# A change to a kernel

A Trainium2 kernel in raw Bass. Each change is traced through the code before it is run; then its result is given, and at the end why.

## The inputs

The reference program's inputs, by name, type and shape:

~~~text
x: float32 [32, 112, 512]
ctx_512: float32 [32, 375, 128]
L0_xattn_Wq: float32 [512, 512]
L0_xattn_Wkv_expand: float32 [1024, 128]
L0_xattn_Wout: float32 [512, 512]
L0_ffn_gate_w: float32 [8, 512]
L0_ffn_expert_fc1: float32 [8, 352, 512]
L0_ffn_expert_fc2: float32 [8, 352, 512]
L0_ffn_expert_proj: float32 [8, 512, 352]
L0_ffn_shared_fc1: float32 [1408, 512]
L0_ffn_shared_fc2: float32 [1408, 512]
L0_ffn_shared_proj: float32 [512, 1408]
L0_ffn_shared_gate_w: float32 [1, 512]
~~~

## The kernel

This version passes the check below. Parts that the changes do not touch are left out, as marked.

~~~python
from contextlib import ExitStack
import numpy as np
import concourse.bass as bass
from concourse import mybir
F32 = mybir.dt.float32
F32R = mybir.dt.float32r
BF16 = mybir.dt.bfloat16
I32 = mybir.dt.int32
ALU = mybir.AluOpType
ACT = mybir.ActivationFunctionType
AX = mybir.AxisListType
P = 128
SEQ = 112
C = 512
KC = C // P
HEADS = 16
HD = C // HEADS
LAT = 128
EXPERTS = 8
TB = 4
GT = TB * SEQ
HT = GT // 2
ST = 512
SB = ST // P
FE = 352
F_AT = (0, P, FE - P)
FC = len(F_AT)
ROUND = 9
FS = 1408
SC = FS // P
EPS = 1e-5
MASKED = -1.0e36
SCALE = HD ** -0.5
def at_least(eng, sem, count):
    if isinstance(count, int) and count <= 0:
        return
    eng.wait_ge(sem, count)
TURNS = [((-1, stage, k), 0, bank) for stage, k, bank in
         (("k0", 0, 6), ("k0", 1, 7), ("q0", 0, 5), ("q0", 1, 4))]
for _j in range(TB):
# ... lines 41 to 49 stand in the diff
class Turns:
    def __init__(self, batches):
        self.batches = batches
    def there(self, g, j, lag):
        if j < 0 or lag is None:
            return g == 0
        return 0 <= g * TB + j - lag < self.batches
    def of(self, g, b):
        return [key for key, lag, bank in TURNS if bank == b and self.there(g, key[0], lag)]
    def nth(self, g, j, stage, part=0):
        if stage not in ("k0", "q0") and j < 0:
            g, j = g - 1, j + TB
        b = self.bank(stage, part)
        return sum(len(self.of(i, b)) for i in range(g)) + self.of(g, b).index((j, stage, part)) + 1
    def bank(self, stage, part=0):
        return next(bank for key, _, bank in TURNS if key[1:] == (stage, part))
def build_program(nc, x, xT, ctxT, wq, wkv, wout, gates, w_experts, w_shared, out):
    NB = x.shape[0]
    NG = NB // TB
    NTOK = NB * SEQ
    TILES = (2 * NTOK + EXPERTS * (P - 1)) // P
    ROUNDS = TILES // ROUND
    PAIRS, SINGLES = 4 * ROUNDS, ROUNDS
    LIST = -(-NTOK // (2 * P)) * 2 * P
    STEPS = LIST // (2 * P)
    SLOTS = EXPERTS * LIST
    NS = NTOK // ST
    assert NB % TB == 0 and NG >= 6 and NTOK % ST == 0 and NS >= 4
    assert 2 * PAIRS + SINGLES == TILES and SINGLES == EXPERTS - 1 and TILES < P
    WJ = 2 * KC * FE + FC * C
    WS = (2 * KC + 4) * P
    ctx = ExitStack()
    with ctx:
        def sem(name):
            return ctx.enter_context(nc.semaphore(name))
        def keep(name, shape, dt=F32):
# ... lines 86 to 92 left out
        psum = ctx.enter_context(nc.psum_tensor("psum", [P, 8, 512], F32))
        def bank(b, rows=P, cols=512):
            return psum[0:rows, b, 0:cols]
# ... lines 96 to 125 left out
        mv1, mv2 = sa("mv1", [SEQ, 2, 2]), sa("mv2", [SEQ, 2, 2])
        rs1, rs2 = sa("rs1", [SEQ, 2, 2]), sa("rs2", [SEQ, 2, 2])
        smax = sa("smax", [SEQ, 4, 4])
        minus_max = sa("minus_max", [SEQ, 4, 4])
        x1 = sa("x1", [SEQ, 2, C])
        xn2 = sa("xn2", [SEQ, 2, C])
        xn2T = sa("xn2T", [P, 2, KC, SEQ])
        logits = sa("logits", [SEQ, TB, EXPERTS + 1])
        rt = {n: sa("rt_" + n, [SEQ, TB, EXPERTS]) for n in
              ("z", "e", "p", "eq", "w", "one1", "one2", "rest", "rank", "pick")}
# ... lines 136 to 214 left out
        names = (
            "w_hi_made w_split gates_loaded consts_made consts_copied lists_zeroed "
            "ctx_loaded ctx_hi_made ctx_split "
            "mean_step wq_centred xT_split stats1 rstd1_made stats2 rstd2_made xn2_ready "
# ... lines 219 to 222 left out
        S = {n: sem(n) for n in names}
# ... lines 224 to 228 left out
        xn2_stored = [sem(f"xn2_stored{i}") for i in range(2)]
# ... lines 230 to 250 left out
        h1_filled, h1_emptied, h2_filled, h2_emptied = [sem(n) for n in ("h1_filled", "h1_emptied", "h2_filled", "h2_emptied")]
# ... lines 252 to 339 left out
            with eng.Fori(2, NS - 1) as g:
                body(g)
            body(NS - 1)
        def first_chunk(g, j):
            return (g - NG) * TB + j if isinstance(g, int) and g >= NG else None
        def is_late(g, n=1):
            return isinstance(g, int) and g >= NG - n
        TAIL_CHUNKS = range(2 * TB, SC)
        TABLE_STEPS = 1 + 5 + EXPERTS - 1 + 5 + 18 + 1
        HALVES = ((0, 1), (2, 3))
        turns = Turns(NB)
        nth, there = turns.nth, turns.there
        WEIGHTS = [(wkv, wkv_raw[:, :], wkv_hi[:, :], wkv_lo[:, :])]
        for n, (w, hi, lo) in enumerate(((wq, wq_hi, wq_lo), (wout, wout_hi, wout_lo))):
            WEIGHTS.append((w, wj_raw[:, n * KC * C:(n + 1) * KC * C],
                            hi[:, :, :].rearrange("p k n -> p (k n)"), lo[:, :, :].rearrange("p k n -> p (k n)")))
        wq_raw = wj_raw[:, 0:KC * C].rearrange("p (k n) -> p k n", k=KC)
        SPLITS = [(0, *WEIGHTS[0][1:])]
        for i in range(2):
            half = slice(i * C // 2, (i + 1) * C // 2)
            SPLITS.append((1, wq_raw[:, :, half], wq_hi[:, :, half], wq_lo[:, :, half]))
        SPLITS.append((2, *WEIGHTS[2][1:]))
        def wait_filled(eng, g, j, stage, part=0):
            eng.wait_ge(filled[turns.bank(stage, part)], nth(g, j, stage, part))
        def wait_emptied(eng, g, j, stage, part=0):
            eng.wait_ge(emptied[turns.bank(stage, part)], nth(g, j, stage, part))
        def groups(body):
            for g in range(NG + 2):
                body(g)
        def is_last(n):
            return isinstance(n, int) and n == NG
        def route_of(n):
            return route_last if is_last(n) else route
        def slots_of(n):
            return slots_last if is_last(n) else slots_i
        def routes(g):
            return not isinstance(g, int) or g >= 2
        def settled(eng):
            eng.sem_inc(S["waits_over"], 1)
        def is_first(g):
            return isinstance(g, int) and g == 0
        def half_of(j):
            return (HT, GT) if j < 2 else (0, HT)
        def halves_split(g, j):
            return 2 * g + (2 if j < 2 else 3)
        def keys_ready(eng, g, j, m):
            if j == 0 and is_first(g):
                wait_emptied(eng, 0, -1, "k0", m // 2)
            else:
                wait_emptied(eng, g, j - 2 + m // 2, "k")
        def queries_ready(eng, g, j, m):
            if not is_first(g):
                wait_emptied(eng, g - 1, m, "q")
            elif j == 0:
                wait_emptied(eng, 0, -1, "q0", m // 2)
            else:
                wait_emptied(eng, 0, m // 2, "q0", 2 + m // 2)
        def before(g, n):
# ... lines 398 to 406 left out
        def _(sp):
# ... lines 408 to 437 left out
            def tail_loads(g, j):
                if g == NG and j == 0:
# ... lines 440 to 443 left out
            def body(g):
                for j in range(TB):
                    t = g * TB + j
                    if isinstance(g, int) and g == NG - 2:
# ... lines 448 to 455 left out
                    if j == 1 and before(g, NG - 1):
                        sp.wait_ge(S["ctx_split"], 2 * g + 2)
                        sp.dma_start(ctx_in[:, :], ctxT[bass.ds(g + 1, 1)].rearrange("a p n -> (a p) n")).then_inc(S["ctx_loaded"], 16)
                    if there(g, j, 2):
                        wait_emptied(sp, g, j, "proj")
                        sp.dma_start(x1_rows[bass.ds(t - 2, 1)].rearrange("a s c -> (a s) c"),
                                     x1[:, j % 2, :]).then_inc(x1_stored[j % 2], 16)
# ... lines 463 to 465 left out
                    if there(g, j, 3):
                        sp.wait_ge(S["xn2_ready"], t - 2)
                        sp.dma_start(normed_rows[bass.ds(t - 3, 1)].rearrange("a s c -> (a s) c"),
                                     xn2[:, (j + 1) % 2, :]).then_inc(xn2_stored[(j + 1) % 2], 16)
                        wait_emptied(sp, g, j, "normT")
                        sp.dma_start(normedT_cols[bass.ds(t - 3, 1)].rearrange("a p k s -> (a p) k s"),
                                     xn2T[:, (j + 1) % 2, :, :]).then_inc(xn2T_stored[(j + 1) % 2], 16)
                    if isinstance(g, int) and g >= NG:
# ... lines 474 to 485 left out
            def expert_of(q, m):
                settled(sp)
# ... lines 488 to 496 left out
            wait_emptied(sp, NG, 1, "proj")
            load_fc(0, 0)
            for i in range(2):
                sp.wait_ge(x1_stored[i], 16 * NB // 2)
                sp.wait_ge(xn2_stored[i], 16 * NB // 2)
                sp.wait_ge(xn2T_stored[i], 16 * NB // 2)
            sp.wait_ge(S["route_stored"], 16 * NG)
# ... lines 504 to 507 left out
            sp.wait_ge(S["lists_stored"], 16 * 2 * TB * NG)
# ... lines 509 to 513 left out
            def load_ids(q, k):
# ... lines 515 to 519 left out
                settled(sp)
# ... lines 521 to 632 left out
        def _(pe):
# ... lines 634 to 640 left out
            def take(g, j, stage, part=0):
                count = nth(g, j, stage, part) - 1
                b = turns.bank(stage, part)
                at_least(pe, emptied[b], count)
                return b
# ... lines 646 to 663 left out
            def first_front():
# ... lines 665 to 667 left out
                for i in range(2):
                    keys(take(0, -1, "k0", i), HALVES[i], 0, HT)
                pe.wait_ge(S["xT_split"], 2)
                for i in range(2):
                    pe.wait_ge(S["w_split"], 2 + i)
                    queries(take(0, -1, "q0", i), 0, HALVES[i], 0, HT)
            def next_front(g, j):
                at, to = half_of(j)
                if is_first(g) and j < 2:
                    pe.wait_ge(S["xT_split"], TB)
                    queries(take(0, j, "q0", 2 + j), 0, HALVES[j], HT, GT)
                if there(g, j, -TB):
                    pe.wait_ge(S["xT_split"], TB * (g + 2))
                    queries(take(g, j, "q"), g + 1, (j,), 0, GT)
                if there(g, j, -2):
                    pe.wait_ge(S["ctx_split"], halves_split(g, j))
                    keys(take(g, j, "k"), HALVES[j % 2], at, to)
            def hidden0(c):
                pe.wait_ge(S["fc0_split"], c + 1)
                if c == 0:
                    pe.wait_ge(S["n0_split"], KC)
                    wait_emptied(pe, NG, 0, "sumT")
                    wait_emptied(pe, NG, 0, "outT")
                for half, (b, filled_0, emptied_0) in enumerate(((5, h1_filled, h1_emptied), (7, h2_filled, h2_emptied))):
                    at_least(pe, emptied_0, c)
                    pairs = []
                    for k in range(KC):
                        cols = slice((half * KC + k) * P, (half * KC + k + 1) * P)
                        pairs.append(((fc0_hi[c % 2][:, cols], fc0_lo[c % 2][:, cols]), (n0_hi[:, k, :], n0_lo[:, k, :])))
                    product(bank(b), pairs).then_inc(filled_0, 1)
            def project0(c):
                pe.wait_ge(S["hs0_split"], c + 1)
                pe.wait_ge(S["pj0_split"], c + 1)
                if c == 0:
                    pe.wait_ge(S["exp_done"], 2 * NB)
                w_hi, w_lo = pj0_hi[:, c % 3, :], pj0_lo[:, c % 3, :]
                for j in range(SB):
                    tok = slice(j * P, (j + 1) * P)
                    a_hi, a_lo = hs0_hi[:, c % 2, tok], hs0_lo[:, c % 2, tok]
                    for q, (u, v) in enumerate(((a_hi, w_hi), (a_hi, w_lo), (a_lo, w_hi))):
                        mm = pe.matmul(bank(j), u, v, start=(c == 0 and q == 0), stop=(c == SC - 1 and q == 2))
                mm.then_inc(S["proj0_done"], 1)
            def ranks(g, j):
                if isinstance(g, int) and g == 2:
                    pe.wait_ge(S["consts_made"], 11)
                pe.wait_ge(S["choice_ready"], g - 1)
                b = take(g, j, "rank")
                pe.matmul(bank(b, SEQ, TB * EXPERTS), before_f[:, :], rt["pick"][:, :, :].rearrange("p b e -> p (b e)"), start=True, stop=False)
                pe.matmul(bank(b, SEQ, TB * EXPERTS), ones_f[:, 0:SEQ], chosen[:, 0:TB, :].rearrange("p b e -> p (b e)"),
                          start=False, stop=True).then_inc(filled[b], 1)
            def step(g, j):
                t = g * TB + j
                tok = slice(j * SEQ, (j + 1) * SEQ)
                if there(g, j, 0):
                    b = take(g, j, "value")
                    product(bank(b, SEQ), [((ctx_hi[:, tok], ctx_lo[:, tok]), (wkv_hi[:, C:2 * C], wkv_lo[:, C:2 * C]))]).then_inc(filled[b], 1)
                if there(g, j, 0):
                    for i in range(2):
                        if not (is_first(g) and j == 0):
                            pe.wait_ge(S["exp_done"], 2 * (t - 1) + i + 1)
                        elif i == 0:
                            pe.wait_ge(S["consts_copied"], 2)
                        settled(pe)
                        for b in range(4):
                            for r in HALVES[i]:
                                rows = slice(r * HD, (r + 1) * HD)
                                at, to = b * HD, min((b + 1) * HD, SEQ)
                                pe.matmul(psum[at:to, r, 0:TB * SEQ], ident_r[rows, r * HD:r * HD + to - at], mask_r[rows, b, :],
                                          start=True, stop=False)
                    for m in range(KC):
                        if j == 0 or (is_first(g) and j == 2 and m % 2 == 0):
                            queries_ready(pe, g, j, m)
                        if j % 2 == 0 and m % 2 == 0:
                            keys_ready(pe, g, j, m)
                        for r in range(4):
                            rows = slice(r * HD, (r + 1) * HD)
                            mm = pe.matmul(psum[0:SEQ, r, m * SEQ:(m + 1) * SEQ], qT[g % 2][rows, m, tok], kT[rows, m, tok],
                                           start=False, stop=(m == KC - 1))
                    mm.then_inc(S["scores_done"], 1)
                if there(g, j, 1):
                    pe.wait_ge(S["exp_done"], 2 * t)
                    for i in range(4):
                        b = take(g, j, "probsT", i)
# ... lines 751 to 754 left out
                if there(g, j, 1):
                    pe.wait_ge(S["rinv_spread"], t)
                    b = take(g, j, "sumT")
# ... lines 758 to 761 left out
                if there(g, j, 1):
                    wait_emptied(pe, g, j - 1, "value")
                    b = take(g, j, "outT")
# ... lines 765 to 771 left out
                def normT():
                    if there(g, j, 3):
                        pe.wait_ge(S["xn2_ready"], t - 2)
                        b = take(g, j, "normT")
                        for k in range(KC):
                            mm = pe.transpose(psum[:, b, k * SEQ:(k + 1) * SEQ], xn2[:, (j + 1) % 2, k * P:(k + 1) * P], ident[0:SEQ, 0:SEQ])
                        mm.then_inc(filled[b], 1)
                def proj():
                    if there(g, j, 2):
# ... lines 781 to 783 left out
                        b = take(g, j, "proj")
                        product(bank(b, SEQ), [((aT_hi[:, j % 2, k, :], aT_lo[:, j % 2, k, :]), (wout_hi[:, k, :], wout_lo[:, k, :]))
                                               for k in range(KC)]).then_inc(filled[b], 1)
                for part in ((proj, normT) if is_late(g, 0) else (normT, proj)):
                    part()
                if is_late(g, -1) and j == 2:
                    ranks(g, j)
                    wait_emptied(pe, NG, 2, "router")
# ... lines 792 to 794 left out
                if there(g, j, 3):
                    if is_first(g):
                        pe.wait_ge(S["gates_loaded"], 16)
                    wait_emptied(pe, g, j, "normT")
                    b = take(g, j, "router")
# ... lines 800 to 850 left out
                mm.then_inc(S["hT_done"], 1)
            def project(q, k):
                w, b = weights_of(k), k % 3
                if first_of(k):
                    n, m = q + k // ROUND, (4 if k % ROUND == 8 else k % ROUND // 2)
                    pe.wait_ge(S["wc_split"], pj_nth(n, m))
                pe.wait_ge(S["hT_split"], tile(q, k) + 1)
                if isinstance(q, int) and tile(q, k) == 0:
                    pe.wait_ge(S["base0_added"], SB)
                elif not (isinstance(q, int) and tile(q, k) == 1):
                    pe.wait_ge(S["y_emptied"], tile(q, k) - 1)
                pairs = []
                for i in range(FC):
                    cols = slice(2 * KC * FE + i * C, 2 * KC * FE + (i + 1) * C)
                    pairs.append(((hT_hi[b][:, i, :], hT_lo[b][:, i, :]), (wj_hi[w][:, cols], wj_lo[w][:, cols])))
                product(bank(Y_BANKS[k % ROUND]), pairs).then_inc(S["y_done"], 1)
            def slot(q, k):
                if is_tile(q, k):
                    hidden(q, k)
                if is_tile(q, k - 1):
                    rows_up(q, k - 1)
                if is_tile(q, k + 2):
                    tokens(q, k + 2)
                if is_tile(q, k - 2):
                    project(q, k - 2)
            def body(q):
                for k in range(ROUND):
                    slot(q, k)
            pe.wait_ge(S["table_ready"], 1)
            wait_emptied(pe, NG + 1, 2, "rank")
            pe.wait_ge(h1_emptied, SC)
            pe.wait_ge(h2_emptied, SC)
            tokens(0, 0)
            project0(SC - 1)
            tokens(0, 1)
            rounds(pe, body)
            for k in range(ROUND, ROUND + 2):
                slot(ROUNDS - 1, k)
            pe.wait_ge(S["y_done"], TILES)
            pe.sem_inc(S["phase_c_done"], 1)
            def hidden_s(g, i):
                if is_opening(g):
                    pe.wait_ge(S["ws_split"], i + 1)
                if i == 0:
                    pe.wait_ge(S["nT_split"], KC * g)
                for c in range(2):
                    b = 4 + 2 * (i % 2) + c
                    at_least(pe, emptied_b[b], nth_b(g, i) - 1)
                    pairs = []
                    for k in range(KC):
                        cols = slice((c * KC + k) * P, (c * KC + k + 1) * P)
                        pairs.append(((ws_hi[i][:, cols], ws_lo[i][:, cols]), (nT_hi[:, k, :], nT_lo[:, k, :])))
                    product(bank(b), pairs).then_inc(filled_b[b], 1)
            def project_s(g, i):
                pe.wait_ge(S["hs_split"], SC * (g - 1) + i + 1)
                if i == 0:
                    if is_opening(g):
                        pe.wait_ge(S["y_emptied"], TILES)
                    else:
# ... lines 910 to 927 left out
        def _(act):
# ... lines 929 to 939 left out
            def evacuate(g, j, stage, part, dst, ms, at, to):
                b = turns.bank(stage, part)
# ... lines 942 to 977 left out
            def body(g):
                if is_first(g):
                    first_front()
                for j in range(TB):
                    t = g * TB + j
                    def rinv_to_rows():
                        b = turns.bank("sumT")
# ... lines 985 to 988 left out
                    if there(g, j, 0):
                        b = turns.bank("value")
                        wait_filled(act, g, j, "value")
                        act.activation(v_sb[:, j % 2, :], bank(b, SEQ), ACT.Copy).then_inc(emptied[b], 1)
                    if there(g, j, 1):
                        for i in range(4):
                            b = turns.bank("probsT", i)
# ... lines 996 to 1016 left out
                    if isinstance(g, int) and g == NG - 2:
# ... lines 1018 to 1033 left out
                    if isinstance(g, int) and g >= NG:
                        if g == NG and j == 0:
# ... lines 1036 to 1120 left out
        def _(pool):
# ... lines 1122 to 1130 left out
            def late_consts():
# ... lines 1132 to 1137 left out
                pool.iota(token_last[:, :], pattern=[[SEQ, TB]], base=(NG - 1) * GT, channel_multiplier=1).then_inc(S["consts_made"], 1)
# ... lines 1139 to 1148 left out
            def inverse_root(mv, rs, slot, stats_sem, made_sem, n, times=1.0):
                at_least(pool, S[made_sem], 2 * n - 2)
                pool.wait_ge(S[stats_sem], n)
                settled(pool)
                pool.tensor_scalar(rs[:, slot, 0:1], mv[:, slot, 1:2], EPS, times, ALU.add, ALU.mult).then_inc(S[made_sem], 1)
                pool.wait_ge(S[made_sem], 2 * n - 1)
                pool.tensor_tensor(rs[:, slot, 1:2], rs[:, slot, 0:1], neg_half[:, :], ALU.pow).then_inc(S[made_sem], 1)
            def split_context(n, g, half):
# ... lines 1157 to 1160 left out
                settled(pool)
                pool.tensor_scalar(ctx_hi[:, at:to], ctx_in[:, at:to], 1.0, 0.0, ALU.mult, ALU.add).then_inc(S["ctx_hi_made"], 1)
                pool.wait_ge(S["ctx_hi_made"], n)
                pool.tensor_tensor(ctx_lo[:, at:to], ctx_in[:, at:to], ctx_hi[:, at:to].bitcast(F32), ALU.subtract).then_inc(S["ctx_split"], 1)
            def scatter(n, items):
                pool.wait_ge(S["slots_ready"], n)
                settled(pool)
                for c, b in items:
                    pool.indirect_dma_start(out=lists_dram, out_offset=bass.IndirectOffsetOnAxis(ap=slots_of(n)[:, c, b:b + 1], axis=0),
                                            in_=(token_last if is_last(n) else token_id)[:, b:b + 1], in_offset=None).then_inc(S["lists_stored"], 16)
            ITEMS = [(c, b) for c in range(2) for b in range(TB)]
            def move_ids(n):
                pool.wait_ge(S["lists_stored"], 16 * 2 * TB * n)
                settled(pool)
                pool.tensor_scalar(token_id[:, :], token_id[:, :], float(GT), 1.0, ALU.add, ALU.mult).then_inc(S["ids_moved"], 1)
                pool.wait_ge(S["ids_moved"], n)
            def scaled_root(t):
                inverse_root(mv1, rs1, t % 2, "stats1", "rstd1_made", t + 1, SCALE ** -2)
            split_context(1, 0, 0)
            mask_consts()
            scaled_root(0)
            late_consts()
            def body(g):
                for j in range(TB):
                    t = g * TB + j
                    if there(g, j, 1):
                        if there(g, j, 2):
                            wait_filled(pool, g, j - 1, "sumT")
# ... lines 1189 to 1203 stand in the diff
                        split_context(2 * g + 3, g + 1, 0)
                    if there(g, j, -1):
                        scaled_root(t + 1)
                    if routes(g - 1) and before(g, NG + 1):
                        if j == 0:
                            if isinstance(g, int) and g == 3:
                                pool.wait_ge(S["lists_zeroed"], 16)
                            else:
# ... lines 1212 to 1217 stand in the diff
                    scatter(g - 1, ITEMS)
            groups(body)
            pool.sem_inc(S["phase_a_done"], 1)
            pool.wait_ge(S["phase_a_done"], 4)
            def fc_high(q, m):
                b = buffer_of(m)
                pool.wait_ge(w_fc_loaded[b], 16 * loads(q, m))
                if is_round(q, 0) and m in (1, 4):
                    pool.wait_ge(S["proj0_done"], SC)
                else:
                    pool.wait_ge(S["h2_done"], last_tile(*user_before(q, m)) + 1)
                settled(pool)
                pool.tensor_scalar(wj_hi[b][:, FC_COLS], wj_raws[b][:, FC_COLS], 1.0, 0.0, ALU.mult, ALU.add).then_inc(S["wc_hi_made"], 1)
            def pj_high(q, m):
                b = buffer_of(m)
                pool.wait_ge(w_pj_loaded[b], 16 * loads(q, m))
                if not (is_round(q, 0) and m in (0, 1, 4)):
                    pool.wait_ge(S["y_done"], last_tile(*user_before(q, m)) + 1)
                settled(pool)
                pool.tensor_scalar(wj_hi[b][:, PJ_COLS], wj_raws[b][:, PJ_COLS], 1.0, 0.0, ALU.mult, ALU.add).then_inc(S["wc_hi_made"], 1)
            def gather(q, k):
                b, nth = turn(q, k)
                if not (isinstance(q, int) and tile(q, k) < 3):
                    pool.wait_ge(S["xT_done"], tile(q, k) - 2)
                pool.wait_ge(ids_loaded[b], 16 * nth)
                settled(pool)
                pool.indirect_dma_start(out=xg[b][:, :], out_offset=None, in_=normed_dram,
# ... lines 1245 to 1259 left out
            def shared_body(g):
                for b in range(SB):
                    at_least(pool, S["routed_added"], 2 * (SB * g + b - 1))
                    pool.wait_ge(S["slot_b_made"], g + 1)
                    settled(pool)
# ... lines 1265 to 1269 left out
        def _(dve):
            CONSTS = 2 + 4 * EXPERTS + 1 + 2 * STEPS + 1
            def stats(src, stat, mv, slot, raw_sem, done_sem, n):
# ... lines 1273 to 1275 left out
                settled(dve)
# ... lines 1277 to 1281 left out
            def centre(half):
                cols = slice(half * C // 2, (half + 1) * C // 2)
                dve.wait_ge(S["mean_step"], 2)
                dve.tensor_tensor(wq_raw[:, :, cols], wq_raw[:, :, cols], bank(0)[:, cols].unsqueeze(1).to_broadcast([P, KC, C // 2]),
                                  ALU.subtract).then_inc(S["wq_centred"], 1)
            def weights_lo(n):
                _, raw, hi, lo = SPLITS[n]
                dve.wait_ge(S["w_hi_made"], n + 1)
                dve.tensor_tensor(lo, raw, hi.bitcast(F32), ALU.subtract).then_inc(S["w_split"], 1)
            def x_lo(t):
                cols = slice(t % TB * SEQ, (t % TB + 1) * SEQ)
                dve.wait_ge(S["xT_hi_made"], t + 1)
                dve.tensor_tensor(xT_lo[t // TB % 2][:, :, cols], xT_raw[:, t % TB, :, :],
                                  xT_hi[t // TB % 2][:, :, cols].bitcast(F32), ALU.subtract).then_inc(S["xT_split"], 1)
# ... lines 1296 to 1314 left out
            weights_lo(0)
            centre(0)
            centre(1)
            weights_lo(1)
            weights_lo(2)
            mask_copies()
            stats1(0)
            x_lo(2)
            x_lo(3)
            weights_lo(3)
            for t in range(TB, 2 * TB):
                x_lo(t)
            SLOT_STEPS = 6
            def rows_copy(g, j):
                t = g * TB + j
                if there(g, j, 3):
                    if there(g, j, 5):
                        wait_filled(dve, g, j - 2, "router")
                        dve.wait_ge(xn2T_stored[(j + 1) % 2], 16 * (2 * g + (j - 3) // 2))
                    b = turns.bank("normT")
                    wait_filled(dve, g, j, "normT")
                    dve.tensor_copy(xn2T[:, (j + 1) % 2, :, :].rearrange("p k s -> p (k s)"), bank(b, P, GT)).then_inc(emptied[b], 1)
            def logits_out(g, j):
                if there(g, j, 3):
                    at_least(dve, S["router_z"], 2 * (g - 1) if j < 3 else 2 * g)
                    b = turns.bank("router")
                    wait_filled(dve, g, j, "router")
                    dve.tensor_copy(logits[:, (j + 1) % TB, :], bank(b, SEQ, EXPERTS + 1)).then_inc(emptied[b], 1)
                if j == 2 and routes(g):
                    b = turns.bank("rank")
                    wait_filled(dve, g, j, "rank")
                    at_least(dve, S["slot_step"], (g - 2) * SLOT_STEPS)
                    dve.tensor_tensor(rt["rank"][:, :, :], bank(b, SEQ, TB * EXPERTS).rearrange("s (b e) -> s b e", b=TB),
                                      list_at[0:SEQ, :, :], ALU.add).then_inc(emptied[b], 1)
            def choices(g, j):
                if j == 0 and routes(g):
                    choose(g - 1, 0)
                if j == 1 and routes(g):
                    choose(g - 1, 1)
                if j == TB - 1 and routes(g):
                    place(g - 1)
            def n0_low(k):
                dve.wait_ge(S["n0_hi_made"], k + 1)
                dve.tensor_tensor(n0_lo[:, k, :], n0_in[k % 2], n0_hi[:, k, :].bitcast(F32), ALU.subtract).then_inc(S["n0_split"], 1)
            def step(g, j):
                t = g * TB + j
                if there(g, j, 1):
                    dve.wait_ge(S["exp_done"], 2 * t)
                    if there(g, j, 2):
                        dve.wait_ge(S["rinv_spread"], t - 1)
                    dve.reciprocal(rinv[:, :], rsum[:, (j + 1) % 2, :]).then_inc(S["rinv_made"], 1)
                if there(g, j, 0):
                    dve.wait_ge(S["rstd1_made"], 2 * (t + 1))
                    dve.wait_ge(S["scores_done"], t + 1)
                    for i in range(2):
                        scores = psum[0:SEQ, 2 * i:2 * i + 2, 0:GT].rearrange("s r (m k) -> s r m k", m=4)
                        dve.tensor_reduce(smax[:, 2 * i:2 * i + 2, :], scores, AX.X, ALU.max).then_inc(S["smax_made"], 1)
                        dve.wait_ge(S["smax_made"], 2 * t + i + 1)
                        dve.tensor_scalar(minus_max[:, 2 * i:2 * i + 2, :], smax[:, 2 * i:2 * i + 2, :], rs1[:, j % 2, 1:2], -1.0, ALU.mult, ALU.mult).then_inc(S["max_made"], 1)
                if is_late(g) and (g == NG - 1 or (g == NG and j == 0)):
# ... lines 1375 to 1379 left out
                if is_late(g) and g == NG - 1 and j == 0:
# ... lines 1381 to 1387 left out
                if there(g, j, 1):
                    at_least(dve, S["attnT_split"], t - 1)
                    b = turns.bank("outT")
                    wait_emptied(dve, g, j, "sumT")
                    wait_filled(dve, g, j, "outT")
                    dve.tensor_tensor(attnT[:, :], bank(b, P, GT), rinvT[:, :], ALU.mult).then_inc(emptied[b], 1)
                if there(g, j, 2):
# ... lines 1395 to 1397 left out
                    at_least(dve, S["xn2_ready"], t - 3)
                    b = turns.bank("proj")
                    wait_filled(dve, g, j, "proj")
                    dve.tensor_tensor(x1[:, j % 2, :], bank(b, SEQ), x_res[:, j % 2, :], ALU.add).then_inc(emptied[b], 1)
# ... lines 1402 to 1405 left out
                if there(g, j, 2):
                    wait_emptied(dve, g, j, "proj")
                    stats(x1[:, j % 2, :], stat2, mv2, j % 2, "stat2_raw", "stats2", t - 1)
                if there(g, j, 1):
                    dve.wait_ge(S["attnT_hi_made"], t)
                    hi = aT_hi[:, (j + 1) % 2, :, :].rearrange("p k s -> p (k s)")
                    dve.tensor_tensor(aT_lo[:, (j + 1) % 2, :, :].rearrange("p k s -> p (k s)"), attnT[:, :],
                                      hi.bitcast(F32), ALU.subtract).then_inc(S["attnT_split"], 1)
# ... lines 1414 to 1425 left out
            def route_z(g):
# ... lines 1427 to 1429 left out
                dve.tensor_tensor(rt["z"][:, :, :], logits[:, :, 0:EXPERTS], spread(rt1["m"][:, :]), ALU.subtract).then_inc(S["router_z"], 1)
                dve.tensor_copy(rt1["g"][:, :], logits[:, :, EXPERTS]).then_inc(S["router_z"], 1)
            CHOICE_STEPS = (10, 11)
            def choose(n, half):
# ... lines 1434 to 1438 left out
                at_least(dve, S["choice_ready"], n - 1)
                dve.wait_ge(S["router_exp"], 2 * n)
                if not (isinstance(n, int) and n == 1) and not is_last(n):
                    dve.wait_ge(S["route_stored"], 16 * (n - 1))
                link(dve.tensor_reduce(rt1["s"][:, :], rt["e"][:, :, :], AX.X, ALU.add))
                link(dve.reciprocal(rt1["r"][:, :], rt1["s"][:, :]))
                link(dve.tensor_tensor(rt["p"][:, :, :], rt["e"][:, :, :], spread(rt1["r"][:, :]), ALU.mult))
                link(dve.tensor_scalar(rt1["g2"][:, :], rt1["ge"][:, :], 1.0, None, ALU.add))
                link(dve.reciprocal(route_of(n)[:, :, 2], rt1["g2"][:, :]))
                choice(n, link, 0, rt["p"], rt["one1"])
                assert count[0] == CHOICE_STEPS[0], count
            def choice(n, link, c, left, one):
                route = route_of(n)
                link(dve.tensor_reduce(route[:, :, c], left[:, :, :], AX.X, ALU.max))
                link(dve.tensor_tensor(rt["eq"][:, :, :], left[:, :, :], spread(route[:, :, c]), ALU.is_equal))
                link(dve.tensor_tensor(rt["w"][:, :, :], rt["eq"][:, :, :], prefer[0:SEQ, :, :], ALU.mult))
                link(dve.tensor_reduce(route[:, :, 5 + c], rt["w"][:, :, :], AX.X, ALU.max))
                link(dve.tensor_tensor(one[:, :, :], prefer[0:SEQ, :, :], spread(route[:, :, 5 + c]), ALU.is_equal))
            def choose_second(n, link):
                link(dve.scalar_tensor_tensor(rt["rest"][:, :, :], rt["one1"][:, :, :], -2.0, rt["p"][:, :, :], ALU.mult, ALU.add))
                choice(n, link, 1, rt["rest"], rt["one2"])
                if isinstance(n, int) and n == 1:
                    dve.wait_ge(S["consts_copied"], CONSTS)
                link(dve.tensor_tensor(rt["pick"][:, :, :], rt["one1"][:, :, :], rt["one2"][:, :, :], ALU.add))
                link(dve.tensor_copy(chosen[:, 0, :], chosen[:, TB, :]))
                for b in range(TB - 1):
                    link(dve.tensor_tensor(chosen[:, b + 1, :], chosen[:, b, :], rt["pick"][:, b, :], ALU.add))
                dve.tensor_tensor(chosen[:, TB, :], chosen[:, TB - 1, :], rt["pick"][:, TB - 1, :], ALU.add).then_inc(S["choice_ready"], 1)
            def place(n):
                link, count = chain("slot_step", (n - 1) * SLOT_STEPS)
                wait_emptied(dve, n + 1, 2, "rank")
                if not (isinstance(n, int) and n == 1) and not is_last(n):
                    dve.wait_ge(S["lists_stored"], 16 * 2 * TB * (n - 1))
                for c, one in enumerate((rt["one1"], rt["one2"])):
                    link(dve.tensor_tensor(rt["eq"][:, :, :], rt["rank"][:, :, :], one[:, :, :], ALU.mult))
                    link(dve.tensor_reduce(route_of(n)[:, :, 3 + c], rt["eq"][:, :, :], AX.X, ALU.add))
                    link(dve.tensor_copy(slots_of(n)[:, c, :], route_of(n)[:, :, 3 + c]))
                assert count[0] == SLOT_STEPS
                dve.sem_inc(S["slots_ready"], 1)
            table_chain = chain("table_step", 1)
            def table_first():
                dve.wait_ge(S["table_step"], 1)
                link, _ = table_chain
                link(dve.tensor_copy(jb["total"][:, :], bank(6, P, EXPERTS)))
                link(dve.tensor_tensor(over[:, :, :, :].rearrange("p e h c -> p e (h c)"), jb["total"][:, :].unsqueeze(2).to_broadcast([P, EXPERTS, 2 * STEPS]),
                                       steps_f[:, :, :, :].rearrange("p e h c -> p e (h c)"), ALU.is_gt))
                link(dve.tensor_reduce(counts[:, :, :], over[:, :, :, :], AX.X, ALU.add))
                link(dve.tensor_tensor(counts[:, :, 0], counts[:, :, 0], counts[:, :, 1], ALU.subtract))
                link(dve.tensor_copy(ends[:, :, :], counts[:, :, :]))
                for e in range(1, EXPERTS):
                    link(dve.tensor_tensor(ends[:, e, :], ends[:, e - 1, :], counts[:, e, :], ALU.add))
                link(dve.tensor_tensor(jb["begin"][:, :], ends[:, :, 1], counts[:, :, 1], ALU.subtract))
                link(dve.tensor_scalar(jb["begin2"][:, :], jb["begin"][:, :], 2.0, None, ALU.mult))
                link(dve.tensor_scalar(jb["end2"][:, :], ends[:, :, 1], 2.0, None, ALU.mult))
                link(dve.tensor_scalar(spilled[:, :], jb["end2"][:, EXPERTS - 1:EXPERTS], -2.0 * PAIRS, 0.0, ALU.add, ALU.max))
                link(dve.tensor_scalar(jb["at"][:, :], ends[:, :, 0], spilled[:, 0:1], 2.0 * PAIRS - 1, ALU.add, ALU.add))
            def table_second():
                link, count = table_chain
                link(dve.tensor_scalar(jb["late"][:, :], jb["at"][:, :], float(TILES), None, ALU.is_ge))
                link(dve.tensor_tensor(jb["tile"][:, :], jb["end2"][:, :], jb["at"][:, :], ALU.subtract))
                link(dve.tensor_tensor(jb["tile"][:, :], jb["tile"][:, :], jb["late"][:, :], ALU.mult))
                link(dve.tensor_tensor(jb["at"][:, :], jb["at"][:, :], jb["tile"][:, :], ALU.add))
                link(dve.scalar_tensor_tensor(jb["odd_at"][:, :], jb["at"][:, :], 1.0, counts[:, :, 0], ALU.add, ALU.mult))
                link(dve.tensor_tensor(jb["from_pair"][:, :], expert_at[:, :], jb["begin2"][:, :], ALU.subtract))
                link(dve.scalar_tensor_tensor(jb["from_odd"][:, :], counts[:, :, 1], 2.0, expert_at[:, :], ALU.mult, ALU.add))
                link(dve.tensor_scalar(jb["pair"][:, :], jb["begin2"][:, :], tile_no[:, 0:1], None, ALU.is_lt))
                link(dve.tensor_scalar(jb["odd"][:, :], jb["end2"][:, :], tile_no[:, 0:1], None, ALU.is_lt))
                link(dve.tensor_tensor(jb["pair"][:, :], jb["pair"][:, :], jb["odd"][:, :], ALU.subtract))
                link(dve.tensor_scalar(jb["odd"][:, :], jb["odd_at"][:, :], tile_no[:, 0:1], None, ALU.is_equal))
                link(dve.scalar_tensor_tensor(jb["tile"][:, :], jb["from_pair"][:, :], tile_no[:, 1:2], jb["pair"][:, :], ALU.add, ALU.mult))
                link(dve.tensor_tensor(jb["from_odd"][:, :], jb["from_odd"][:, :], jb["odd"][:, :], ALU.mult))
# ... lines 1510 to 1512 left out
                link(dve.tensor_tensor(jb["pair"][:, :], jb["pair"][:, :], expert_no[:, :], ALU.mult))
                link(dve.tensor_reduce(tile_cols[:, 0:1], jb["pair"][:, :], AX.X, ALU.add))
                assert count[0] == TABLE_STEPS - 2, count
                dve.scalar_tensor_tensor(moved[:, :], jb["begin"][:, :], 2.0 * P, list_at[:, 0, :], ALU.mult, ALU.subtract).then_inc(S["place_step"], 1)
                dve.scalar_tensor_tensor(last_from[:, :], counts[:, :, 1], 2.0 * P, list_at[:, 0, :], ALU.mult, ALU.add).then_inc(S["place_step"], 1)
                dve.tensor_tensor(jb["at"][:, :], jb["at"][:, :], jb["end2"][:, :], ALU.subtract).then_inc(S["place_step"], 1)
                dve.wait_ge(S["place_step"], 3)
                dve.tensor_scalar(last_by[:, :], jb["at"][:, :], float(P), None, ALU.mult).then_inc(S["place_step"], 1)
# ... lines 1521 to 1525 left out
            def fc0_low(c):
                dve.wait_ge(S["fc0_hi_made"], c + 1)
                dve.tensor_tensor(fc0_lo[c % 2], w0_raw[c % 2][:, 0:2 * KC * P], fc0_hi[c % 2].bitcast(F32), ALU.subtract).then_inc(S["fc0_split"], 1)
            def pj0_low(c):
                dve.wait_ge(S["pj0_hi_made"], c + 1)
                dve.tensor_tensor(pj0_lo[:, c % 3, :], w0_raw[c % 2][:, 2 * KC * P:WS], pj0_hi[:, c % 3, :].bitcast(F32),
                                  ALU.subtract).then_inc(S["pj0_split"], 1)
            def chunk0(c, g=None, j=None):
                if g == NG + 1 and j == 2:
# ... lines 1535 to 1541 left out
                if g is not None and not (g == NG + 1 and j == 2):
# ... lines 1543 to 1546 left out
                dve.tensor_tensor(h_0[:, :], bank(7), silu_0[:, :], ALU.mult).then_inc(h2_emptied, 1)
                if g == NG and j == 2:
                    route_z(g)
                dve.wait_ge(S["hs0_hi_made"], c + 1)
                dve.tensor_tensor(hs0_lo[:, c % 2, :], h_0[:, :], hs0_hi[:, c % 2, :].bitcast(F32), ALU.subtract).then_inc(S["hs0_split"], 1)
            def body(g):
                for j in range(TB):
# ... lines 1554 to 1558 left out
                    if isinstance(g, int) and g >= NG:
                        if g == NG and j == 0:
                            pj0_low(0)
                        chunk0(first_chunk(g, j), g, j)
                        if g == NG + 1 and j == 3:
                            table_second()
            groups(body)
            def tokens_lo(q, k):
# ... lines 1567 to 1569 left out
                dve.tensor_tensor(flat[0], bank(XT_BANK), flat[1].bitcast(F32), ALU.subtract).then_inc(S["gT_split"], 1)
            def h_of(q, k):
# ... lines 1572 to 1575 left out
                dve.tensor_tensor(h_c[:, :], bank(H2_BANK, P, FE), silu_c[:, :], ALU.mult).then_inc(S["h_made"], 1)
            def rows_lo(q, k):
# ... lines 1578 to 1580 left out
                dve.tensor_tensor(flat[0], bank(HT_BANK, P, FC * P), flat[1].bitcast(F32), ALU.subtract).then_inc(S["hT_split"], 1)
            def fc_low(q, m):
                b = buffer_of(m)
                dve.wait_ge(S["wc_hi_made"], fc_nth(q, m))
                dve.tensor_tensor(wj_lo[b][:, FC_COLS], wj_raws[b][:, FC_COLS], wj_hi[b][:, FC_COLS].bitcast(F32), ALU.subtract).then_inc(S["wc_split"], 1)
            def pj_low(q, m):
                b = buffer_of(m)
                dve.wait_ge(S["wc_hi_made"], pj_nth(q, m))
                dve.tensor_tensor(wj_lo[b][:, PJ_COLS], wj_raws[b][:, PJ_COLS], wj_hi[b][:, PJ_COLS].bitcast(F32), ALU.subtract).then_inc(S["wc_split"], 1)
            def split_ws_lo(i):
                raw = wj_raw[:, (i % 2) * WS:(i % 2 + 1) * WS]
                dve.wait_ge(S["ws_hi_made"], i + 1)
                dve.tensor_tensor(ws_lo[i], raw, ws_hi[i].bitcast(F32), ALU.subtract).then_inc(S["ws_split"], 1)
            def split_nT_lo(g):
                for k in range(KC):
                    dve.wait_ge(S["nT_hi_made"], KC * (g - 1) + k + 1)
                    dve.tensor_tensor(nT_lo[:, k, :], nT_in[:, k, :], nT_hi[:, k, :].bitcast(F32), ALU.subtract).then_inc(S["nT_split"], 1)
# ... lines 1598 to 1621 left out
            for b in range(SB):
                dve.scalar_tensor_tensor(base0[:, b, :], bank(b), route_b0[:, b, 2:3], base0[:, b, :],
                                         ALU.mult, ALU.add).then_inc(S["base0_added"], 1)
# ... lines 1625 to 1629 left out
            def place_routed(g):
# ... lines 1631 to 1640 left out
                link(dve.tensor_tensor(far[:, :, :, :], far[:, :, :, :], of_expert(last_by), ALU.mult))
                link(dve.tensor_tensor(far[:, :, :, :], far[:, :, :, :], of_expert(moved), ALU.add))
                link(dve.tensor_tensor(far[:, :, :, :], far[:, :, :, :], hit[:, :, :, :], ALU.mult))
# ... lines 1644 to 1647 left out
            def add_routed(g, b):
                dve.wait_ge(S["base_loaded"], 16 * (g + 1))
                dve.wait_ge(routed_loaded[b % 2], 32 * (2 * g + b // 2 + 1))
                for c in range(2):
                    dve.scalar_tensor_tensor(base[:, b, :], routed[:, b % 2, c, :], route_b[:, b, c:c + 1], base[:, b, :],
                                             ALU.mult, ALU.add).then_inc(S["routed_added"], 1)
                    dve.wait_ge(S["routed_added"], 2 * (SB * g + b) + c + 1)
            def shared_body(g):
                for i in range(SC):
# ... lines 1657 to 1662 left out
                    dve.tensor_tensor(h_s[:, :], bank(b), silu_s[:, :], ALU.mult).then_inc(emptied_b[b], 1)
                    dve.wait_ge(S["hs_hi_made"], SC * (g - 1) + i + 1)
                    dve.tensor_tensor(hs_lo[:, i % 2, :], h_s[:, :], hs_hi[:, i % 2, :].bitcast(F32), ALU.subtract).then_inc(S["hs_split"], 1)
# ... lines 1666 to 1684 left out
                for b in range(SB):
# ... lines 1686 to 1689 left out
                    dve.scalar_tensor_tensor(base[:, b, :], bank(b), route_b[:, b, 2:3], base[:, b, :],
                                             ALU.mult, ALU.add).then_inc(S["shared_added"], 1)
# ... lines 1692 to 1735 left out
~~~

## The check

Each version is built for the chip and then run in the instruction-level simulator with its race detector on. The run must end, and the outputs must be finite and agree with the reference within bounds. A version can fail by a data race, a semaphore race, a deadlock, NaN or inf, wrong values, a read of memory that it has not written, or a refusal by the build. The simulator fills memory that was never written with NaN and refuses most reads of bytes that still belong to an earlier tile. The race detector takes semaphore waits and drains, with what follows from them, as order. Queue order serves between TensorE's matmuls and transposes, except in the row-tile case below; on another engine it does not order a compute instruction's write after an earlier compute instruction's read, whatever the distance. It also counts as data races, when nothing orders them, two engines on one PSUM bank and 32-partition quadrant, reads included; two matmuls from different row tiles of one tiling mode into one bank and quadrant; and two Pool instructions in which different Q7 cores both read or both write the same 16 partitions, the cores being counted from each operand's start partition. A wait on an engine's compute instruction covers its earlier compute instructions. Most reads of SBUF or PSUM bytes last written under another tensor's name are refused, padding included.

## Change 1, to the kernel above

~~~diff
--- before.py
+++ after.py
@@ -41,9 +41,8 @@
     TURNS += [((_j, "value", 0), 0, 4)]
     TURNS += [((_j, "probsT", k), 1, (7, 5, 4, 6)[k]) for k in range(4)]
     TURNS += [((_j, "sumT", 0), 1, 5), ((_j, "outT", 0), 1, 7),
+              *([((_j, "rank", 0), 2 * TB, 7)] if _j == 2 else []),
               ((_j, "normT", 0), 3, 6), ((_j, "proj", 0), 2, 4), ((_j, "router", 0), 3, 6)]
-    if _j == 2:
-        TURNS += [((_j, "rank", 0), 2 * TB, 4)]
     if _j < 2:
         TURNS += [((_j, "q0", 2 + _j), None, 6)]
     TURNS += [((_j, "q", 0), -TB, 5), ((_j, "k", 0), -2, 7)]
@@ -1189,15 +1188,6 @@
                         pool.wait_ge(S["rinv_made"], t)
                         settled(pool)
                         pool.tensor_copy(rinv_wide[:, :, :], rinv[:, :].unsqueeze(2).to_broadcast([SEQ, HEADS, HD])).then_inc(S["rinv_spread"], 1)
-                    if there(g, j, 3):
-                        inverse_root(mv2, rs2, (j + 1) % 2, "stats2", "rstd2_made", t - 2)
-                        if there(g, j, 5):
-                            wait_filled(pool, g, j - 2, "normT")
-                            pool.wait_ge(xn2_stored[(j + 1) % 2], 16 * (2 * g + (j - 3) // 2))
-                        pool.wait_ge(S["rstd2_made"], 2 * (t - 2))
-                        settled(pool)
-                        pool.tensor_scalar(xn2[:, (j + 1) % 2, :], x1[:, (j + 1) % 2, :], mv2[:, (j + 1) % 2, 0:1], rs2[:, (j + 1) % 2, 1:2],
-                                           ALU.subtract, ALU.mult).then_inc(S["xn2_ready"], 1)
                     if j == 0 and before(g, NG):
                         split_context(2 * g + 2, g, 1)
                     if j == 2 and before(g, NG - 1):
@@ -1212,6 +1202,15 @@
                                 move_ids(g - 3)
                         if j < 3:
                             scatter(g - 2, ITEMS[3 * j:3 * j + 3])
+                    if there(g, j, 2):
+                        inverse_root(mv2, rs2, j % 2, "stats2", "rstd2_made", t - 1)
+                        if there(g, j, 4):
+                            wait_filled(pool, g, j - 1, "normT")
+                            pool.wait_ge(xn2_stored[j % 2], 16 * ((t - 2) // 2))
+                        pool.wait_ge(S["rstd2_made"], 2 * (t - 1))
+                        settled(pool)
+                        pool.tensor_scalar(xn2[:, j % 2, :], x1[:, j % 2, :], mv2[:, j % 2, 0:1], rs2[:, j % 2, 1:2],
+                                           ALU.subtract, ALU.mult).then_inc(S["xn2_ready"], 1)
                 if isinstance(g, int) and g >= NG:
                     if g == NG:
                         move_ids(g - 2)
~~~

### Trace

1. The hunks in order.
   - TURNS: the key `(2, "rank", 0)` with lag `2 * TB` moves from bank 4 (after `proj`) to bank 7 (after `outT`). This changes `filled`/`emptied` counts on banks 4 and 7, and the bank used by `ranks`, `logits_out` and `place`.
   - Pool, removed block: at step t it produced `xn2` for batch t-3, after the `rinv_spread` copy.
   - Pool, added block: at the end of step t it produces `xn2` for batch t-2. It touches `mv2`, `rs2`, `x1`, `xn2`, and waits on `stats2`, `rstd2_made`, `filled` of `normT`, and `xn2_stored`.

2. Added block, indices. First trip is g=0, j=2, t=2: `inverse_root(mv2, rs2, j % 2, "stats2", "rstd2_made", t - 1)` has slot 0, n=1. DVE's `stats(x1[:, j % 2, :], stat2, mv2, j % 2, ..., t - 1)` runs at the same t with the same slot and count. At t=9 both give slot 1, count 8. The last trip is t=NB+1, count NB. `groups` unrolls in Python, so every g is an integer. Operands and engine are unchanged in kind, all in SBUF. The indices close.

3. Does the overwrite of `xn2[:, j % 2]` wait for its old readers? Batch t-2 replaces batch t-4.
   - PE transposes batch t-4 at step t-1, and `wait_filled(pool, g, j - 1, "normT")` names that turn. For j=0, `nth` maps j=-1 to (g-1, 3). The guard `there(g, j, 4)` first holds at t=4, when `normT` at t=3 exists.
   - The store of batch t-4 is number (t-4)//2 + 1 = (t-2)//2 on semaphore `xn2_stored[t % 2]`. The wait is `16 * ((t - 2) // 2)`; at t=4 this is 16, at t=5 it is 16 on the other semaphore. The two waits together close both readers.

4. Are `rs2`, `mv2` and `x1` safe? The `pow` into `rs2[:, slot, 1:2]` follows `at_least(pool, S[made_sem], 2 * n - 2)`. That waits on the previous batch's `pow`, issued after the `xn2` instruction of two batches ago, so that read is covered. DVE rewrites `x1` and `mv2` behind `at_least(dve, S["xn2_ready"], t - 3)`, which is batch t-4, the previous occupant. Closed.

5. Does the earlier place of the block create a cycle? Relative to other Pool work, `xn2` of batch t-3 now runs at the end of step t-1, just ahead of `rinv_spread` for step t. It needs `stats2` >= t-2, from DVE step t-1, which needs `proj` of PE step t-1. DVE step t-1 waits only for `rinv_spread` >= t-2, `rstd1_made` >= 2t (from `scaled_root` in Pool step t-2) and `xn2_ready` >= t-4. All are earlier in Pool order. The printed lines show no cycle.

6. Rank on bank 7, middle groups. The bank's j=2 turns are `probsT` 0, `outT`, `rank`, `k`. `take(g, j, "k")` now waits until `rank` is emptied, so `ranks` must be issued before `next_front` for that step. The call of `ranks` for g <= NG is in lines left out. DVE empties the rank in `logits_out`; formerly `value` of (g, 3) on bank 4 waited for that same emptying before the scores of (g, 3), so DVE did not need those scores first. No deadlock is shown, and none is ruled out by the unseen call order.

7. Who else uses bank 7 in the late groups? `hidden0` writes it: `((5, h1_filled, h1_emptied), (7, h2_filled, h2_emptied))`. On c=0 it waits for `wait_emptied(pe, NG, 0, "sumT")` and `wait_emptied(pe, NG, 0, "outT")`. After that it waits only for `at_least(pe, emptied_0, c)`, that is `h2_emptied` >= c. DVE reads it in `chunk0`: `dve.tensor_tensor(h_0[:, :], bank(7), silu_0[:, :], ALU.mult).then_inc(h2_emptied, 1)`. `first_chunk` gives chunk 2 at (NG, 2) and chunk 6 at (NG+1, 2), so these chunks are live at both steps.

8. Does `rank` exist there? `there(g, 2, 8)` at g=NG gives NB+2-8 = NB-6, in range; at g=NG+1 it gives NB-2, also in range. Both late ranks are therefore taken on bank 7, between chunks of the shared hidden layer. Formerly they were on bank 4, which neither `hidden0` nor `project0` (banks 0 to 3) touches.

9. What orders the rank against the chunks? `ranks` waits for `choice_ready` >= g-1 and, through `take`, for `emptied[7]`. The semaphore `h2_emptied` is separate and appears in neither. In the other direction, `hidden0` never waits for `emptied[7]` beyond `outT` of (NG, 0). Take (NG, 2), with both possible PE orders:
   - If `hidden0(2)` is issued before `ranks`, its bank 7 result is read by DVE in `chunk0(2)` at (NG, 2). `choice_ready` = NG-1 comes from `choose(g - 1, 1)` at (NG, 1), earlier on DVE, so it cannot cover that read. The rank matmul with `start=True` writes rows 0 to 111, columns 0 to 31 of the bank while `h2` is pending or being read.
   - If `hidden0(2)` comes after `ranks`, it waits for `h2_emptied` >= 2, which `chunk0(1)` supplies at (NG, 1). DVE's rank read in `logits_out` at j=2 is not covered by that count, so the hidden matmul can write bank 7 under the read.

10. Could another wait close it by accident? `fc0_split` >= c+1 is produced by DVE's `fc0_low(c)`; its call place is left out. Covering the rank read would need `fc0_low(2)` to follow `logits_out(NG, 2)`, and the same for chunk 6. The router wait at (NG+1, 2), `wait_emptied(pe, NG, 2, "router")`, concerns the older step's bank 6. `wait_emptied(pe, NG + 1, 2, "rank")` comes only after the groups. No printed line orders the pairs. PE queue order serves between the two matmuls but does nothing against DVE.

11. What follows? The Trainium skill's PSUM page says a TensorE write and a VectorE access to one bank and quadrant at once collide even on disjoint columns, and that guarding must go by bank. Here the bytes overlap as well. Wrong values for the rank or the first 32 hidden columns could follow, but the detector meets the unordered accesses first.

12. Weighing: the `xn2` move is consistent in counts and buffers. The fault is the late rank on bank 7, shared with `h2` of `hidden0` under a different semaphore, at (NG, 2) and again at (NG+1, 2). Either PE order leaves one side open on the printed lines. A deadlock from an unseen call order ranks below it. The forecast is a data race on PSUM bank 7 between TensorE and the Vector engine.

Verdict before the run: it fails with a data race (chance of passing: 9 in 100).

### Result

The version failed with a data race.

~~~text
PsumBankConflict: PSUM bank conflict (core 0): DVE READ(psum) and the earlier PE WRITE(psum) both use PSUM bank 7, partitions 0-31, and nothing orders them: the earlier instruction is PE instruction #3760 and engine DVE is only synchronized with PE instructions through #3746.
Prior Instruction I-6565 :  PE Matmult out=[dt.float32@psum_set+3584:[[4096, 112], [1, 32]]] in=[dt.float32@chosen_set:[[40, 112], [1, 32]], dt.float32@ones_f_set:[[128, 112], [1, 112]]] start_tensor_calc=False stop_tensor_calc=True tile_size=(128, 128) tile_position=(0, 0)  update:S[filled7]++1
Current Instruction I-15864 : DVE TensorTensor wait:S[h2_filled]>=6 out=[dt.float32@h_0_set:[[512, 128], [1, 512]]] in=[dt.float32@psum_set+3584:[[4096, 128], [1, 512]], dt.float32@silu_0_set:[[512, 128], [1, 512]]] op=AluOpType.mult  update:S[h2_emptied]++1
~~~

## Trying a fix

Step 9, first case, on bank 7 in the late groups. The writer is the `rank` matmul, PE #3760, with `filled7`. The DVE read waits `h2_filled` >= 6, so it is chunk 5 at (NG+1, 1). DVE has synchronized only through #3746. Bank 4 avoids both hidden banks.

~~~diff
--- before.py
+++ after.py
@@ -42,6 +42,7 @@
     TURNS += [((_j, "probsT", k), 1, (7, 5, 4, 6)[k]) for k in range(4)]
     TURNS += [((_j, "sumT", 0), 1, 5), ((_j, "outT", 0), 1, 7),
-              *([((_j, "rank", 0), 2 * TB, 7)] if _j == 2 else []),
               ((_j, "normT", 0), 3, 6), ((_j, "proj", 0), 2, 4), ((_j, "router", 0), 3, 6)]
+    if _j == 2:
+        TURNS += [((_j, "rank", 0), 2 * TB, 4)]
     if _j < 2:
         TURNS += [((_j, "q0", 2 + _j), None, 6)]
~~~

With `rank` on bank 4 after `proj`, its producer, reader and next user share `filled[4]` and `emptied[4]`, while `hidden0` keeps banks 5 and 7 and `project0` banks 0 to 3. The bank counts are those of the passing kernel. The earlier `xn2` block stays. Its waits name earlier work, but its overlap with left-out readers, or a fault hidden behind the first, remains a small risk. Chance of passing: 90 in 100.

The patched version passed the check.

The run confirms that `rank` on bank 4 and the earlier `xn2` block pass together; a chip was not tried. The patch cures the fault: a rank write can no longer meet a hidden result. It gives up the change's move of `rank` to bank 7, in the middle groups too. The reported collision was one read; the line moved back also covers the turns at (NG, 2).

## Why change 1 failed

Rule: accesses by two engines to one PSUM bank and quadrant need an order, whatever the columns; the check and the skill's PSUM page state it. The rank met is likely that of (NG+1, 2), its `choice_ready` likely raised before chunk 5's read. Before the change bank 4 kept it apart. On a chip, rows 0 to 111, columns 0 to 31 of the hidden result could be overwritten, besides a possible collision (not run).

The trace in hindsight. Steps 7 to 9 decided it: separate semaphores on bank 7. The forecast was right, but the chunk was not: steps 7, 9 and 10 pair the ranks with chunks 2 and 6, and the message names chunk 5.

Step 5 is false where it says that "DVE step t-1 waits only for" three counts. It also waits, among others, on `exp_done`, `scores_done` and `sumT` emptied, and the last needs `rinv_spread` >= t-1, which Pool gives earlier in that step. Step 7's "waits only for" `h2_emptied` omits `fc0_split` >= c + 1, which step 10 supplies.

Steps 6, 9 and 10 rested on left-out calls; the run reported no race at (NG, 2), where step 12 also puts the fault. The patched version keeps the `xn2` move and passes, so that move does not fail this check with `rank` on bank 4.

To carry over. When a PSUM turn moves to another bank, check every later phase that uses that bank under different semaphores, tail groups included, and pair the moved write with the previous tenant's unread result as well as with the next tenant's write.
